# Start-up ordering on the SP queue of the per-head query and key weight loads and their split copies saved to DRAM

A Trainium2 kernel in raw Bass, reviewed for correctness before it was run.

## The reference

~~~python
import numpy as np
import jax
import jax.numpy as jnp
def _softmax(x, axis=-1):
    return jax.nn.softmax(x, axis=axis)
def _gelu(x):
    return jax.nn.gelu(x, approximate=True)
def _silu(x):
    return jax.nn.silu(x)
def _sigmoid(x):
    return jax.nn.sigmoid(x)
def _layernorm(x, axis=-1, eps=1e-05):
    m = jnp.mean(x, axis=axis, keepdims=True)
    v = jnp.var(x, axis=axis, keepdims=True)
    return (x - m) / jnp.sqrt(v + eps)
def _scatter_add(tgt, idx, src, axis=0):
    return tgt.at[idx].add(src)
def _segment_sum(src, seg, n):
    return jax.ops.segment_sum(src, seg, n)
kernel_name = 'mk_flamingo_gated_d1_seqx_r8_0289f3'
def setup_inputs(seed: int=0):
    np.random.seed(seed)
    _w = jnp.asarray
    def _rec_inputs():
        import jax
        import jax.numpy as jnp
        _rk = jax.random.key(seed)
        x = 7.22e-05 + 1 * jax.random.normal(jax.random.fold_in(_rk, 1), (32, 64, 512), jnp.float32)
        _lenS = 64 - jax.random.randint(jax.random.fold_in(_rk, 7), (32,), 0, max(1, 64 // 4) + 1, jnp.int32)
        _lenS2 = 64 - jax.random.randint(jax.random.fold_in(_rk, 8), (32,), 0, max(1, 64 // 4) + 1, jnp.int32)
        _ctx_4096P = jax.random.normal(jax.random.fold_in(_rk, 11), (32, 16, 512), jnp.float32)
        _ctx_4096c = jax.random.dirichlet(jax.random.fold_in(_rk, 511), 0.3 * jnp.ones((16,), jnp.float32), (32, 64))
        _ctx_4096t = jnp.einsum('bsk,bkd->bsd', _ctx_4096c, _ctx_4096P)
        _ctx_4096t = _ctx_4096t * jax.lax.rsqrt(jnp.mean(jnp.square(_ctx_4096t)) + 1e-12) * 0.953939
        ctx_4096 = 4.13588e-05 + 0.999923 * (_ctx_4096t + 0.3 * jax.random.normal(jax.random.fold_in(_rk, 611), (32, 64, 512), jnp.float32))
        fside_Bx32xSxS2_0 = 1.74963e-06 + 0.0200011 * jax.random.normal(jax.random.fold_in(_rk, 13), (32, 32, 64, 64), jnp.float32)
        _validS = jnp.arange(64)[None, :] < _lenS[:, None]
        _validS2 = jnp.arange(64)[None, :] < _lenS2[:, None]
        _causal = jnp.tril(jnp.ones((64, 64), dtype=bool))
        mask_BxSxS2_bk0 = jnp.logical_not(jnp.broadcast_to(_validS2[:, None, :], (32, 64, 64)))
        _g = jax.random.normal(jax.random.fold_in(_rk, 9001), (2, 1), jnp.float32)
        _g = jnp.sign(_g) * jnp.maximum(jnp.abs(_g), 1.0) + (_g == 0) * 1.0
        g_xattn = _g[0]
        g_ffn = _g[1]
        return (x, ctx_4096, fside_Bx32xSxS2_0, mask_BxSxS2_bk0, g_xattn, g_ffn)
    x, ctx_4096, fside_Bx32xSxS2_0, mask_BxSxS2_bk0, g_xattn, g_ffn = _rec_inputs()
    def _L0_xattn_setup():
        import jax, jax.numpy as jnp
        import numpy as np
        B, S, D, H, DH = (2, 128, 512, 32, 128)
        key = jax.random.key(seed)
        ks = jax.random.split(key, 7)
        hidden_q = jax.random.normal(ks[0], (B, S, D), dtype=jnp.float32)
        hidden_kv = jax.random.normal(ks[1], (B, S, D), dtype=jnp.float32)
        attention_mask = jnp.tril(jnp.ones((B, S, S), dtype=bool))
        position_bias = jax.random.normal(ks[2], (B, H, S, S), dtype=jnp.float32) * 0.02
        Wq = jax.random.normal(ks[3], (D, H * DH), dtype=jnp.float32) * 0.02
        Wk = jax.random.normal(ks[4], (D, H * DH), dtype=jnp.float32) * 0.02
        Wv = jax.random.normal(ks[5], (D, H * DH), dtype=jnp.float32) * 0.02
        Wo = jax.random.normal(ks[6], (H * DH, D), dtype=jnp.float32) * 0.02
        return {'hidden_q': hidden_q, 'hidden_kv': hidden_kv, 'attention_mask': attention_mask, 'position_bias': position_bias, 'Wq': Wq, 'Wk': Wk, 'Wv': Wv, 'Wo': Wo}
    _L0_xattn_all = _L0_xattn_setup()
    _L0_xattn_in = {k: v for k, v in _L0_xattn_all.items() if k in ('Wq', 'Wk', 'Wv', 'Wo')}
    del _L0_xattn_all
    def _L0_ffn_setup():
        import jax, jax.numpy as jnp
        import numpy as np
        LORA_RANK = 16
        LORA_ALPHA = 16
        LORA_SCALE = LORA_ALPHA / LORA_RANK
        key = jax.random.key(seed)
        k1, k2, k3, k4, k5 = jax.random.split(key, 5)
        B, S, D_IN, D_OUT, N_LORA, R = (8, 256, 512, 512, 3, LORA_RANK)
        std = 1.0 / np.sqrt(D_IN)
        x = jax.random.normal(k1, (B, S, D_IN), dtype=jnp.float32)
        weight = jax.random.truncated_normal(k2, -3.0, 3.0, (D_OUT, D_IN), dtype=jnp.float32) * std
        bias = jax.random.normal(k3, (D_OUT,), dtype=jnp.float32) * 0.01
        lora_A = jax.random.normal(k4, (N_LORA, R, D_IN), dtype=jnp.float32) * std
        lora_B = jax.random.normal(k5, (N_LORA, D_OUT, R), dtype=jnp.float32) * 0.02
        lora_start_indices = jnp.arange(4, dtype=jnp.int64) * 2
        return {'x': x, 'weight': weight, 'bias': bias, 'lora_A': lora_A, 'lora_B': lora_B, 'lora_start_indices': lora_start_indices}
    _L0_ffn_all = _L0_ffn_setup()
    _L0_ffn_in = {k: v for k, v in _L0_ffn_all.items() if k in ('weight', 'bias', 'lora_A', 'lora_B', 'lora_start_indices')}
    del _L0_ffn_all
    return {'x': x, 'ctx_4096': ctx_4096, 'fside_Bx32xSxS2_0': fside_Bx32xSxS2_0, 'mask_BxSxS2_bk0': mask_BxSxS2_bk0, 'g_xattn': g_xattn, 'g_ffn': g_ffn, 'L0_xattn_Wq': _L0_xattn_in['Wq'], 'L0_xattn_Wk': _L0_xattn_in['Wk'], 'L0_xattn_Wv': _L0_xattn_in['Wv'], 'L0_xattn_Wo': _L0_xattn_in['Wo'], 'L0_ffn_weight': _L0_ffn_in['weight'], 'L0_ffn_bias': _L0_ffn_in['bias'], 'L0_ffn_lora_A': _L0_ffn_in['lora_A'], 'L0_ffn_lora_B': _L0_ffn_in['lora_B'], 'L0_ffn_lora_start_indices': _L0_ffn_in['lora_start_indices']}
def reference(x, ctx_4096, fside_Bx32xSxS2_0, mask_BxSxS2_bk0, g_xattn, g_ffn, L0_xattn_Wq, L0_xattn_Wk, L0_xattn_Wv, L0_xattn_Wo, L0_ffn_weight, L0_ffn_bias, L0_ffn_lora_A, L0_ffn_lora_B, L0_ffn_lora_start_indices):
    import jax
    import jax.numpy as jnp
    def _L0_xattn_ref(hidden_q, hidden_kv, attention_mask, position_bias, Wq, Wk, Wv, Wo):
        import jax, jax.numpy as jnp
        import numpy as np
        B, S, D, H, DH = (2, 128, 512, 32, 128)
        b, lq, _ = hidden_q.shape
        lk = hidden_kv.shape[1]
        h, dh = (H, DH)
        q = (hidden_q @ Wq).reshape(b, lq, h, dh)
        k = (hidden_kv @ Wk).reshape(b, lk, h, dh)
        v = (hidden_kv @ Wv).reshape(b, lk, h, dh)
        scale = 1.0 / jnp.sqrt(jnp.asarray(dh, dtype=q.dtype))
        score = jnp.einsum('bqhd,bkhd->bhqk', q, k) * scale + position_bias
        mask = attention_mask[:, None, :, :]
        neg_inf = jnp.asarray(-jnp.inf, dtype=score.dtype)
        score = jnp.where(mask, score, neg_inf)
        probs = jax.nn.softmax(score, axis=-1)
        probs = jnp.where(mask, probs, jnp.asarray(0, dtype=probs.dtype))
        ctx = jnp.einsum('bhqk,bkhd->bqhd', probs, v).reshape(b, lq, h * dh)
        return ctx @ Wo
    def _L0_ffn_ref(x, weight, bias, lora_A, lora_B, lora_start_indices):
        import jax, jax.numpy as jnp
        import numpy as np
        LORA_RANK = 16
        LORA_ALPHA = 16
        LORA_SCALE = LORA_ALPHA / LORA_RANK
        y = jnp.einsum('bsd,od->bso', x, weight) + bias
        B = x.shape[0]
        seg = jnp.searchsorted(lora_start_indices, jnp.arange(B), side='right') - 1
        adapter_idx = jnp.clip(seg - 1, 0, lora_A.shape[0] - 1)
        A = lora_A[adapter_idx]
        Bw = lora_B[adapter_idx]
        lo = jnp.einsum('bsr,bor->bso', jnp.einsum('bsd,brd->bsr', x, A), Bw) * LORA_SCALE
        use_lora = (seg > 0)[:, None, None]
        return y + jnp.where(use_lora, lo, jnp.zeros((), dtype=y.dtype))
    x = x + jnp.tanh(g_xattn[0]) * _L0_xattn_ref(_layernorm(x, axis=-1), ctx_4096, mask_BxSxS2_bk0, fside_Bx32xSxS2_0, L0_xattn_Wq, L0_xattn_Wk, L0_xattn_Wv, L0_xattn_Wo)
    x = x + jnp.tanh(g_ffn[0]) * _L0_ffn_ref(_layernorm(x, axis=-1), L0_ffn_weight, L0_ffn_bias, L0_ffn_lora_A, L0_ffn_lora_B, L0_ffn_lora_start_indices)
    return x
_drawn_inputs = setup_inputs
def setup_inputs(seed=0):
    import zlib
    import numpy as np
    out = dict(_drawn_inputs(seed))
    spreads = {}
    factors = {'fside_Bx32xSxS2_0': 26.912, 'L0_ffn_bias': 8.0}
    for name, (base, spread) in spreads.items():
        noise = np.random.default_rng([zlib.crc32(name.encode()), seed]).standard_normal(out[name].shape)
        drawn = base * np.exp(spread * noise) if base else spread * noise
        out[name] = jnp.asarray(drawn.astype(out[name].dtype))
    for name, factor in factors.items():
        out[name] = (out[name] * factor).astype(out[name].dtype)
    return out
~~~

## The kernel before

This version failed with a data race:

~~~text
RaceCondition: Single-core race (core 0)
WRITE(raw_q) without proper synchronization with prior op WRITE(raw_q) that updates raw_q_in to 16, but this WRITE only waited on raw_q_in >= 0. Both are SDMA packets (numbered per (queue, engine) ring, over the whole run, in the order their producers registered them): prior is packets on HWDGE queue of Activation (qActDynamicHW) engines 0,1,2,3,4,5,6,7,8,9,10,11,12,13,14,15 (#5 on engine 0); current is packets on HWDGE queue of SP (qSPDynamicHW) engines 0,1,2,3,4,5,6,7,8,9,10,11,12,13,14,15 (#11 on engine 0): different DMA queues, and nothing but a waited semaphore orders packets across queue [cut]
Prior Instruction I-12093 : ACT DMACopy out=[dt.float32@raw_q_set:[[512, 128], [1, 512]]] in=[dt.float32@in_wq_set:[[512, 128], [1, 512]]] queue=qActDynamicHW mode=Copy oob_is_err=True cce_op=AluOpType.bypass single_packet=False ant_dge_precooked=True  update:S[raw_q_in]+=16
Current Instruction I-63 :  SP DMACopy out=[dt.float32@raw_q_set:[[512, 128], [1, 512]]] in=[dt.float32@in_wq_set+65536:[[512, 128], [1, 512]]] queue=qSPDynamicHW mode=Copy oob_is_err=True cce_op=AluOpType.bypass single_packet=False ant_dge_precooked=True  update:S[raw_q_in]+=16
~~~

Parts that the change does not touch are left out, as marked.

~~~python
from contextlib import ExitStack
import numpy as np
import concourse.bass as bass
from concourse import mybir
F32 = mybir.dt.float32
F32R = mybir.dt.float32r
I32 = mybir.dt.int32
U8 = mybir.dt.uint8
ALU = mybir.AluOpType
ACT = mybir.ActivationFunctionType
X = mybir.AxisListType.X
P = 128
NB = 32
S = 64
D = 512
H = 32
DH = 128
NL = 3
R = 16
C = D // P
BLK = 512
BLOCKS = NB * S // BLK
PB = BLK // P
BATCHES = BLK // S
G = 4
GROUPS = BLOCKS * H // G
FIRST_GROUPS = H // G
SLOTS = BLOCKS * H
LAST = SLOTS - 1
OT_BUFS = 5
BIAS_ROW = S
PAIR = 2 * P
SCALE = float(DH) ** -0.5
EPS = 1e-5
MASKED = -1e30
LEAD, FFN = 0, 1
FFN_SUMS, FFN_PIECES, FFN_TURNS, LORA, DENSE = (5, 6), (7, 8, 11, 12), (9, 10, 13, 14), (15, 16), (17, 18, 19, 20)
X_LOAD, LEAD_SUMS, LEAD_PIECES, LEAD_TURNS = 21, (22, 25), (23, 24, 27, 28), (25, 26, 29, 30)
LORA_PIECES = (5, 6)
def turn_at(n):
    b, s = divmod(n, H)
    if n < SLOTS and b > 0 and s in FFN_TURNS:
        return FFN, b - 1, FFN_TURNS.index(s)
    if n < SLOTS and b < BLOCKS - 1 and s in LEAD_TURNS:
        return LEAD, b + 1, LEAD_TURNS.index(s)
    return None
def sums_at(n):
    b, s = divmod(n, H)
    if n < SLOTS and b > 0 and s in FFN_SUMS:
        return FFN, b - 1, FFN_SUMS.index(s)
    if n < SLOTS and b < BLOCKS - 1 and s in LEAD_SUMS:
        return LEAD, b + 1, LEAD_SUMS.index(s)
    return None
def lora_at(n):
    b, s = divmod(n, H)
    return (b - 1, LORA.index(s)) if n < SLOTS and b > 0 and s in LORA else None
def dense_at(n):
    b, s = divmod(n, H)
    return (b - 1, DENSE.index(s)) if n < SLOTS and b > 0 and s in DENSE else None
def piece_at(n):
    b, s = divmod(n, H)
    if n < SLOTS and b == 0 and s in LORA_PIECES:
        return 2 + LORA_PIECES.index(s), "lora", LORA_PIECES.index(s)
    if n < SLOTS and b > 0 and s in FFN_PIECES:
        return 8 * b + FFN_PIECES.index(s), "dense", FFN_PIECES.index(s)
    if n < SLOTS and b < BLOCKS - 1 and s in LEAD_PIECES:
        return 8 * b + 4 + LEAD_PIECES.index(s), "context", LEAD_PIECES.index(s)
    return None
PIECES = 28
def run(norm, b):
    if norm == LEAD:
        return max(2 * b - 1, 0)
    return 2 * b + 2 if b < BLOCKS - 1 else 2 * BLOCKS - 1
def values_at(n):
    if n % G == G - 1 and n < LAST:
        return n // G + 1, (0, 1)
    if n % G == 0 and 0 < n < SLOTS:
        return n // G, (2, 3)
    return None
def output_at(n):
    if n % G in (1, 2) and n > G and n < SLOTS:
        return n // G - 1, (0, 1) if n % G == 1 else (2, 3)
    return None
def jobs_in(n):
    found = []
    if values_at(n):
        found += [("v", values_at(n)[0], t) for t in values_at(n)[1]]
    if output_at(n):
        found += [("o", output_at(n)[0], t) for t in output_at(n)[1]]
    if turn_at(n):
        found += [("turn", *turn_at(n))]
    if lora_at(n):
        found += [("lora", *lora_at(n))]
    if dense_at(n):
        found += [("dense", *dense_at(n))]
    return found
FIRST_JOBS = [("v", 0, t) for t in range(PB)] + [("turn", LEAD, 0, t) for t in range(PB)]
LAST_JOBS = ([("o", GROUPS - 1, t) for t in range(PB)] + [("turn", FFN, BLOCKS - 1, t) for t in range(PB)]
             + [("lora", BLOCKS - 1, p) for p in range(2)] + [("dense", BLOCKS - 1, t) for t in range(PB)])
ALL_JOBS = FIRST_JOBS + [j for n in range(SLOTS) for j in jobs_in(n)] + LAST_JOBS
NUMBER = {j: i for i, j in enumerate(ALL_JOBS)}
ROUNDED = {}
for _j in ALL_JOBS:
    if _j[0] in ("v", "turn"):
        ROUNDED[_j] = len(ROUNDED) + 1
def raw_count(n):
    return n if n <= H - G else n - 2
def flamingo_block(nc, x, ctxt, pair_bias, mask, wq, wk, wv, wo, g_xattn, g_ffn, wf, fbias, lora_a, lora_b,
                   lora_starts, lora_const, out):
    with ExitStack() as ctx:
        def sb(name, shape, dt=F32):
            return ctx.enter_context(nc.sbuf_tensor(name, shape, dt))
        def two(name, shape):
            return [sb(f"{name}_{p}", shape, F32R) for p in ("hi", "lo")]
        def pb(name):
            return ctx.enter_context(nc.psum_tensor(name, [P, 512], F32))
        def sem(name):
            return ctx.enter_context(nc.semaphore(name))
        xt = [two(f"xt{i}", [P, C, BLK]) for i in range(2)]
        ct = [two(f"ct{i}", [P, C, BLK]) for i in range(2)]
        acc = [sb(f"acc{i}", [P, PB, D]) for i in range(2)]
        raw_q, raw_k = sb("raw_q", [P, C, DH]), sb("raw_k", [P, C, DH])
        raw_vo = [sb(f"raw_vo{i}", [P, 512]) for i in range(2)]
        q_both, k_both = (sb(f"w{m}", [P, 2, C, DH], F32R) for m in "qk")
        v_both, o_both = sb("wv", [P, C, 2, G * DH], F32R), sb("wo", [P, G, 2, D], F32R)
        q_w, k_w = ([both[:, p, :, :] for p in range(2)] for both in (q_both, k_both))
        v_w, o_w = ([both[:, :, p, :] for p in range(2)] for both in (v_both, o_both))
        wq_split, wk_split = (nc.dram_tensor(f"w{m}_split", [H, P, 2 * C * DH], F32, kind="Internal").ap()
                              for m in "qk")
        wv_split, wo_split = (nc.dram_tensor(f"w{m}_split", [FIRST_GROUPS * G, P, 2 * D], F32, kind="Internal").ap()
                              for m in "vo")
        qt = two("qt", [P, BLK])
        kt = sb("kt", [P, PB, 2, P], F32R)
        v = two("v", [P, 3, PB, G * DH // 2])
        ot = [two(f"ot{i}", [P, BLK]) for i in range(OT_BUFS)]
        pt = sb("pt", [P, PB, 2, P], F32R)
        raw_bias = [sb(f"raw_bias{i}", [P, 2, PB, S]) for i in range(2)]
        score = sb("score", [P, PB, S])
        attn = sb("attn", [P, BLK])
        prob = sb("prob", [P, PB, S])
        kept_gate = sb("kept_gate", [P, BLOCKS * PB])
        row_max = sb("row_max", [P, PB])
        row_sum = sb("row_sum", [P, PB])
        row_inv = sb("row_inv", [P, PB])
        row_scale = sb("row_scale", [P, PB])
        mask_u8 = sb("mask_u8", [P, BLOCKS * PB, S], U8)
        mask_add = sb("mask_add", [P, PB, S])
        row_kept = sb("row_kept", [P, BLOCKS * PB])
        a_w, b_w = two("a", [P, C, P]), two("b", [P, D])
        lora_u = sb("lora_u", [P, PAIR])
        stage = [sb(f"stage{i}", [P, 512]) for i in range(2)]
        xn = [sb(f"xn{i}", [P, D]) for i in range(2)]
        lo_t = two("lora", [P, 2, PAIR])
        stats = sb("stats", [P, PB, 6])
        mean_var = sb("mean_var", [P, PB, 2])
        var_eps = sb("var_eps", [P, PB])
        minus_half = sb("minus_half", [P, PB])
        rstd = sb("rstd", [P, PB])
        ident = sb("ident", [P, P])
        g_in = sb("g_in", [P, 2])
        gate = sb("gate", [P, 2])
        starts_i = sb("starts_i", [P, 4], I32)
        starts_f = sb("starts_f", [P, 4])
        lconst = sb("lconst", [P, NB + 1])
        seg = sb("seg", [P, NB])
        seg_j = sb("seg_j", [P, NB])
        use = sb("use", [P, NB])
        q_bank, k_bank = pb("q_bank"), pb("k_bank")
        vo_bank = [pb(f"vo_bank{i}") for i in range(2)]
        s_two = ctx.enter_context(nc.psum_tensor("s_two", [P, PB, 2, P], F32))
        pv_two = ctx.enter_context(nc.psum_tensor("pv_two", [P, PB, 2, P], F32))
        turned = pv_two[:, 0, :, :].rearrange("p a (c s) -> p (a c) s", s=S)
        raw_q_in, raw_k_in, mask_in, gate_in, g1_in, starts_in, const_in = (
            sem(f"{m}_in") for m in ("raw_q", "raw_k", "mask", "gate", "g1", "starts", "const"))
        raw_vo_in, stage_in, bias_in, lead_ct_in = (
            [sem(f"{m}_in{i}") for i in range(2)] for m in ("raw_vo", "stage", "bias", "lead_ct"))
        x_in, lead_wv_in, stored = ([sem(f"{m}{i}") for i in range(PB)] for m in ("x_in", "lead_wv_in", "stored"))
        q_ps, k_ps, s_ps, pv_ps, vo_ps = (sem(f"{m}_ps") for m in ("q", "k", "s", "pv", "vo"))
        q_hi, k_hi, vo_hi, pt_hi, ot_hi, wq_hi, wk_hi, wv_hi, wo_hi, stage_hi, lead_ct_hi, lora_hi = (
            sem(f"{m}_hi") for m in ("q", "k", "vo", "pt", "ot", "wq", "wk", "wv", "wo", "stage", "lead_ct", "lora"))
        q_lo, k_lo, pt_lo, ot_lo, wq_lo, wk_lo, wv_lo, wo_lo, stage_lo, lead_ct_lo, lora_lo = (
            sem(f"{m}_lo") for m in ("q", "k", "pt", "ot", "wq", "wk", "wv", "wo", "stage", "lead_ct", "lora"))
        wq_saved, wk_saved, wv_saved, wo_saved, wq_back, wk_back, wv_back, wo_back = (
            sem(f"w{m}_{w}") for w in ("saved", "back") for m in "qkvo")
        vo_free, ot_b, ot_sum, acc_done = sem("vo_free"), sem("ot_b"), sem("ot_sum"), sem("acc_done")
        gate_done, exp_done, var_done, pow_done, bias_done = (
            sem(f"{m}_done") for m in ("gate", "exp", "var", "pow", "bias"))
        score_b_done, score_done, max_done, shift_done, sum_done, inv_done, rscale_done, prob_done = (
            sem(f"{m}_done") for m in ("score_b", "score", "max", "shift", "sum", "inv", "rscale", "prob"))
        stats_done, aggr_done, rstd_done, xn_done = (
            sem(f"{m}_done") for m in ("stats", "aggr", "rstd", "xn"))
        ident_done, zero_done, seg_done, mask_done, kept_done, half_done, row_done, pt_zero, square_done, turn_done = (
            sem(f"{m}_done") for m in ("ident", "zero", "seg", "mask", "kept", "half", "row", "pt_zero", "square", "turn"))
        def parts(pair, *at):
            return [p[at] for p in pair]
        def cols(i, n):
            return slice(i * n, (i + 1) * n)
        def by(bank, n):
            return bank[:, :].rearrange("p (a b) -> p a b", a=n)
        def flat(t):
            return t.rearrange("p a b -> p (a b)")
        def f32(part):
            return part.bitcast(F32)
        def v_at(part, g, t):
            return v[part][:, 0:g % 2 + 2:g % 2 + 1, t, :]
        def wait(eng, done, count):
            if count > 0:
                eng.wait_ge(done, count)
        def bank_of(job):
            return vo_bank[NUMBER[job] % 2]
        def k_part(part):
            return kt[:, :, part, :]
        def mm3(pe, to, left, right, first, last):
            pe.matmul(to, left[0], right[0], start=first, stop=False)
            pe.matmul(to, left[0], right[1], start=False, stop=False)
            return pe.matmul(to, left[1], right[0], start=False, stop=last)
        def both(pe, to, left, right):
            pe.matmul(to, left[0], right, start=True, stop=False)
            return pe.matmul(to[:, 0, :], left[1], right[:, 0], start=False, stop=True)
        block = ctx.enter_context(nc.Block())
        @block.sync
        def _(sp):
            def load(to, src, done):
                sp.dma_start(to, src).then_inc(done, 16)
            def all_of(both):
                return f32(both[:, :, :, :].rearrange("p a b c -> p (a b c)"))
            def head(m):
                if 2 <= m <= H:
                    sp.wait_ge(wq_lo, m)
                    load(wq_split[m - 1], all_of(q_both), wq_saved)
                if m < H:
                    load(flat(raw_q[:, :, :]), wq[m], raw_q_in)
                if 2 <= m <= H:
                    sp.wait_ge(wk_lo, m)
                    load(wk_split[m - 1], all_of(k_both), wk_saved)
                if m < H:
                    load(flat(raw_k[:, :, :]), wk[m], raw_k_in)
            def head_back(n):
                if n == H:
                    sp.wait_ge(wq_saved, 16 * H)
                    sp.wait_ge(wk_saved, 16 * H)
                sp.wait_ge(q_ps, n)
                load(all_of(q_both), wq_split[n % H], wq_back)
                sp.wait_ge(k_ps, n)
                load(all_of(k_both), wk_split[n % H], wk_back)
            def save_pair(n):
                i, g = n % G, n // G
                for k in range(2):
                    if i in (1, 2) and g + 1 < FIRST_GROUPS:
                        c = 2 * (i - 1) + k
                        sp.wait_ge(wv_lo, C * (g + 1) + c + 1)
                        load(wv_split[C * (g + 1) + c], f32(flat(v_both[:, c, :, :])), wv_saved)
                    elif i in (G - 1, 0) and 0 < n <= H:
                        of, h = (g, k) if i == G - 1 else (g - 1, 2 + k)
                        sp.wait_ge(wo_lo, G * of + h + 1)
                        load(wo_split[G * of + h], f32(flat(o_both[:, h, :, :])), wo_saved)
            def pair_back(n):
                i, g = n % G, n // G
                for k in range(2):
                    if i in (1, 2) and FIRST_GROUPS <= g + 1 < GROUPS:
                        c = 2 * (i - 1) + k
                        sp.wait_ge(wv_saved, 16 * C * FIRST_GROUPS)
                        sp.wait_ge(vo_ps, NUMBER["v", g, PB - 1] + 1)
                        load(f32(flat(v_both[:, c, :, :])), wv_split[C * ((g + 1) % FIRST_GROUPS) + c], wv_back)
                    elif i in (G - 1, 0) and n > H:
                        of, h = (g, k) if i == G - 1 else (g - 1, 2 + k)
                        sp.wait_ge(wo_saved, 16 * G * FIRST_GROUPS)
                        sp.wait_ge(vo_ps, NUMBER["o", of - 1, PB - 1] + 1)
                        load(f32(flat(o_both[:, h, :, :])), wo_split[G * (of % FIRST_GROUPS) + h], wo_back)
            def raw_pair(n):
                i, g = n % G, n // G
                for k in range(2):
                    if i in (1, 2) and g + 1 < FIRST_GROUPS:
                        piece = 2 * (i - 1) + k
                        wait(sp, wo_lo, G * (g - 1) + 2 + k + 1 if i == 1 else 0)
                        wait(sp, wv_lo, G * (g + 1) + k + 1 if i == 2 else 0)
                        load(raw_vo[k][:, :], wv[C * (g + 1) + piece], raw_vo_in[k])
                    elif i == G - 1 and n < H:
                        wait(sp, wv_lo, min(G * (g + 1) + 2 + k + 1, G * FIRST_GROUPS))
                        wait(sp, wo_lo, G * (g - 1) + 2 + k + 1)
                        load(raw_vo[k][:, :], wo[G * g + k], raw_vo_in[k])
                    elif i == 0 and 0 < n <= H:
                        sp.wait_ge(wo_lo, G * (g - 1) + k + 1)
                        load(raw_vo[k][:, :], wo[G * (g - 1) + 2 + k], raw_vo_in[k])
            def bias(m):
                wait(sp, score_b_done, 2 * m - 2)
                load(raw_bias[m % 2][:, :, :, :].rearrange("p a b c -> p (a b c)"), pair_bias[m], bias_in[m % 2])
            def piece(z):
                if z >= PIECES:
                    return
                b, s = divmod(z, 8)
                to, done = stage[z % 2], stage_in[z % 2]
                wait(sp, stage_lo, z - 1 if z >= 4 else 0)
                if z == 2:
                    sp.wait_ge(zero_done, 1)
                    sp.dma_start(by(to, C)[:, :, 0:NL * R], lora_a).then_inc(done, 16)
                elif z == 3:
                    sp.wait_ge(zero_done, 2)
                    sp.dma_start(to[0:NL * R, :], lora_b).then_inc(done, 16)
                    sp.dma_start(to[BIAS_ROW:BIAS_ROW + 1, :], fbias).then_inc(done, 16)
                elif s < 4:
                    load(to[:, :], wf[s], done)
                else:
                    load(to[:, :], ctxt[C * (b + 1) + s - 4], done)
            def store(b, t):
                sp.wait_ge(vo_free, NUMBER["dense", b, t] + 1)
                sp.dma_start(out[PB * b + t], acc[b % 2][:, t, :]).then_inc(stored[t], 16)
            for c in range(2):
                load(xn[c][:, :], ctxt[c], lead_ct_in[c])
                load(acc[0][:, c, :], x[c], x_in[c])
            for c in range(2):
                load(stage[c][:, :], ctxt[2 + c], stage_in[c])
                load(acc[0][:, 2 + c, :], x[2 + c], x_in[2 + c])
            sp.dma_start(mask_u8[:, :, :], mask).then_inc(mask_in, 16)
            bias(0)
            bias(1)
            head(1)
            raw_pair(1)
            piece(2)
            piece(3)
            sp.wait_ge(wq_lo, 1)
            load(wq_split[0], all_of(q_both), wq_saved)
            sp.wait_ge(wk_lo, 1)
            load(wk_split[0], all_of(k_both), wk_saved)
            sp.wait_ge(wv_lo, C)
            for c in range(C):
                load(wv_split[c], f32(flat(v_both[:, c, :, :])), wv_saved)
            for n in range(SLOTS):
                b, s = divmod(n, H)
                if n > 0:
                    save_pair(n - 1)
                if n + 2 <= H:
                    head(n + 2)
                if H <= n + 1 < SLOTS:
                    head_back(n + 1)
                    pair_back(n)
                if n % 2 == 0 and 2 <= n < SLOTS - 2:
                    bias(n // 2 + 1)
                if n > 0:
                    raw_pair(n + 1)
                at = piece_at(n)
                if at:
                    piece(at[0] + 2)
                if dense_at(n):
                    store(*dense_at(n))
                if s == X_LOAD and b < BLOCKS - 1:
                    if b == 0:
                        sp.wait_ge(wv_lo, C)
                    for t in range(PB):
                        wait(sp, stored[t], 16 * b)
                        load(acc[(b + 1) % 2][:, t, :], x[PB * (b + 1) + t], x_in[t])
            for t in range(PB):
                store(BLOCKS - 1, t)
            for t in range(PB):
                sp.wait_ge(stored[t], 16 * BLOCKS)
        @block.tensor
        def _(pe):
            def queries(n):
                b = n // H
                if n % H == 0:
                    pe.wait_ge(vo_free, NUMBER["turn", LEAD, b, PB - 1] + 1)
                if n < H:
                    pe.wait_ge(wq_lo, n + 1)
                else:
                    pe.wait_ge(wq_back, 16 * (n - H + 1))
                wait(pe, q_lo, n)
                for c in range(C):
                    mm = mm3(pe, q_bank[:, :], parts(q_w, slice(None), c, slice(None)),
                             parts(xt[b % 2], slice(None), c, slice(None)), c == 0, c == C - 1)
                mm.then_inc(q_ps, 1)
            def keys(n):
                b = n // H
                if n < H:
                    pe.wait_ge(wk_lo, n + 1)
                else:
                    pe.wait_ge(wk_back, 16 * (n - H + 1))
                wait(pe, k_lo, n)
                for c in range(C):
                    mm = mm3(pe, k_bank[:, :], parts(k_w, slice(None), c, slice(None)),
                             parts(ct[b % 2], slice(None), c, slice(None)), c == 0, c == C - 1)
                mm.then_inc(k_ps, 1)
            def context_ready(b):
                if b == 0:
                    pe.wait_ge(lead_ct_lo, 2)
                    pe.wait_ge(stage_lo, 2)
                else:
                    pe.wait_ge(stage_lo, 8 * b)
            def values(g, t):
                job, b = ("v", g, t), g // (H // G)
                if t == 0:
                    if g < FIRST_GROUPS:
                        pe.wait_ge(wv_lo, C * (g + 1))
                    else:
                        pe.wait_ge(wv_back, 16 * C * (g - FIRST_GROUPS + 1))
                    if g % (H // G) == 0:
                        context_ready(b)
                wait(pe, vo_free, NUMBER[job] - 1)
                for c in range(C):
                    mm = mm3(pe, bank_of(job)[:, :], parts(ct[b % 2], slice(None), c, cols(t, P)),
                             parts(v_w, slice(None), c, slice(None)), c == 0, c == C - 1)
                mm.then_inc(vo_ps, 1)
            def output(g, t):
                job = ("o", g, t)
                if t == 0:
                    pe.wait_ge(ot_lo, G * (g + 1))
                    if g < FIRST_GROUPS:
                        pe.wait_ge(wo_lo, G * (g + 1))
                    else:
                        pe.wait_ge(wo_back, 16 * G * (g - FIRST_GROUPS + 1))
                wait(pe, vo_free, NUMBER[job] - 1)
                for h in range(G):
                    mm = mm3(pe, bank_of(job)[:, :], parts(ot[(G * g + h) % OT_BUFS], slice(None), cols(t, P)),
                             parts(o_w, slice(None), h, slice(None)), h == 0, h == G - 1)
                mm.then_inc(vo_ps, 1)
            def main_job(n, k):
                if values_at(n):
                    g, tiles = values_at(n)
                    values(g, tiles[k])
                elif output_at(n):
                    g, tiles = output_at(n)
                    output(g, tiles[k])
            def scores(n):
                pe.wait_ge(q_lo, n + 1)
                pe.wait_ge(k_lo, n + 1)
                wait(pe, score_done, n)
                for m in range(PB):
                    mm = both(pe, s_two[:, m, :, :], parts(qt, slice(None), cols(m, P)), kt[:, m, :, :])
                mm.then_inc(s_ps, 1)
            def attention(n):
                g, h = divmod(n, G)
                pe.wait_ge(vo_free, NUMBER["v", g, PB - 1] + 1)
                pe.wait_ge(pt_lo, n + 1)
                wait(pe, ot_sum, n)
                for t in range(PB):
                    mm = both(pe, pv_two[:, t, :, :], parts(v, slice(None), h // 2 * (1 + g % 2), t, cols(h % 2, DH)), pt[:, t, :, :])
                mm.then_inc(pv_ps, 1)
            def turn(norm, b, t):
                job = ("turn", norm, b, t)
                pe.wait_ge(xn_done, PB * run(norm, b) + t + 1)
                wait(pe, vo_free, NUMBER[job] - 1)
                for c in range(C):
                    mm = pe.transpose(bank_of(job)[:, cols(c, P)], xn[t % 2][:, cols(c, P)], ident[:, :])
                mm.then_inc(vo_ps, 1)
            def lora_inner(b, p):
                job = ("lora", b, p)
                wait(pe, vo_free, max(NUMBER[job] - 1, NUMBER["turn", FFN, b, 2 * p + 1] + 1))
                if b == 0:
                    pe.wait_ge(stage_lo, 4)
                for c in range(C):
                    mm = mm3(pe, bank_of(job)[:, 0:PAIR], parts(a_w, slice(None), c, slice(None)),
                             parts(xt[b % 2], slice(None), c, cols(p, PAIR)), c == 0, c == C - 1)
                mm.then_inc(vo_ps, 1)
            def dense(b, t):
                job = ("dense", b, t)
                if t == 0:
                    pe.wait_ge(stage_lo, 8 * min(b + 1, BLOCKS - 1) + C)
                wait(pe, vo_free, NUMBER[job] - 1)
                f_w = ct[0 if b == BLOCKS - 1 else b % 2]
                for c in range(C):
                    mm3(pe, bank_of(job)[:, :], parts(xt[b % 2], slice(None), c, cols(t, P)),
                        parts(f_w, slice(None), c, slice(None)), c == 0, False)
                pe.wait_ge(lora_lo, 2 * b + t // 2 + 1)
                mm3(pe, bank_of(job)[:, :], parts(lo_t, slice(None), t // 2, cols(t % 2, P)),
                    parts(b_w, slice(None), slice(None)), False, True).then_inc(vo_ps, 1)
            def slot(n):
                if n > 0:
                    queries(n)
                    keys(n)
                    main_job(n, 0)
                    main_job(n, 1)
                if turn_at(n):
                    turn(*turn_at(n))
                if lora_at(n):
                    lora_inner(*lora_at(n))
                if dense_at(n):
                    dense(*dense_at(n))
                scores(n)
                if n > 0:
                    attention(n - 1)
            pe.wait_ge(ident_done, 2)
            for t in range(PB):
                values(0, t)
            keys(0)
            for t in range(PB):
                turn(LEAD, 0, t)
            queries(0)
            for n in range(SLOTS):
                slot(n)
            attention(LAST)
            for t in range(PB):
                output(GROUPS - 1, t)
            for t in range(PB):
                turn(FFN, BLOCKS - 1, t)
            for p in range(2):
                lora_inner(BLOCKS - 1, p)
            for t in range(PB):
                dense(BLOCKS - 1, t)
        @block.scalar
        def _(act):
            def hi(to, src, done, func=ACT.Copy):
                act.activation(to, src, func).then_inc(done, 1)
            def weights_q(m):
                act.wait_ge(raw_q_in, 16 * (m + 1))
                wait(act, q_ps, m)
                wait(act, wq_saved, 16 * m)
                hi(q_w[0][:, :, :], raw_q[:, :, :], wq_hi)
            def weights_k(m):
                act.wait_ge(raw_k_in, 16 * (m + 1))
                wait(act, k_ps, m)
                wait(act, wk_saved, 16 * m)
                hi(k_w[0][:, :, :], raw_k[:, :, :], wk_hi)
            def weights_vo(n):
                i, g = n % G, n // G
                for k in range(2):
                    if i in (1, 2) and g + 1 < FIRST_GROUPS:
                        act.wait_ge(wv_saved, 16 * C * (g + 1))
                        act.wait_ge(raw_vo_in[k], 16 * raw_count(n))
                        act.wait_ge(vo_ps, NUMBER["v", g, PB - 1] + 1)
                        hi(v_w[0][:, 2 * (i - 1) + k, :], raw_vo[k][:, :], wv_hi)
                    elif i in (G - 1, 0) and 0 < n <= H:
                        of = g if i == G - 1 else g - 1
                        wait(act, wo_saved, 16 * G * of)
                        act.wait_ge(raw_vo_in[k], 16 * raw_count(n))
                        if of > 0:
# ... lines 525 to 864 left out
        def _(pool):
            def lo(to, src, of, done):
                pool.tensor_tensor(to, src, f32(of), ALU.subtract).then_inc(done, 1)
            def weights_q(m):
                pool.wait_ge(wq_hi, m + 1)
                lo(q_w[1][:, :, :], raw_q[:, :, :], q_w[0][:, :, :], wq_lo)
            def weights_k(m):
                pool.wait_ge(wk_hi, m + 1)
                lo(k_w[1][:, :, :], raw_k[:, :, :], k_w[0][:, :, :], wk_lo)
            def weights_v(n):
                i, g = n % G, n // G
# ... lines 876 to 969 left out
_OUTS = [((NB, S, D), "float32")]
def kernel(**inputs):
# ... lines 972 to 980 left out
    arrays = {
# ... lines 982 to 996 left out
        "lora_const": _np.concatenate([_np.tile(_np.arange(NB, dtype=_np.float32), (P, 1)),
# ... lines 998 to 1001 left out
    args = [nc.dram_tensor(k, v.shape, _mybir.dt.from_np(v.dtype), kind="ExternalInput").ap()
            for k, v in arrays.items()]
    args.append(nc.dram_tensor("out_0", (BLOCKS * PB, P, D), _mybir.dt.float32, kind="ExternalOutput").ap())
# ... lines 1005 to 1008 left out
~~~

## The change

The kernel splits each head's fp32 weights into high and low float32r parts during the first block, saves both parts to DRAM, and reloads them for the three later blocks. The change makes `head(1)` follow the same rule as every later head: wait until head 0's low part is done, save the split weights, and only then load the next raw weights into `raw_q` and `raw_k`. The separate saves of head 0 further down the preamble become redundant and are removed. The second raw load is thereby ordered behind the first one, which the Activation queue issues.

~~~diff
--- before.py
+++ after.py
@@ -224,14 +224,14 @@
                 sp.dma_start(to, src).then_inc(done, 16)
             def all_of(both):
                 return f32(both[:, :, :, :].rearrange("p a b c -> p (a b c)"))
             def head(m):
-                if 2 <= m <= H:
+                if 1 <= m <= H:
                     sp.wait_ge(wq_lo, m)
                     load(wq_split[m - 1], all_of(q_both), wq_saved)
                 if m < H:
                     load(flat(raw_q[:, :, :]), wq[m], raw_q_in)
-                if 2 <= m <= H:
+                if 1 <= m <= H:
                     sp.wait_ge(wk_lo, m)
                     load(wk_split[m - 1], all_of(k_both), wk_saved)
                 if m < H:
                     load(flat(raw_k[:, :, :]), wk[m], raw_k_in)
@@ -317,12 +317,8 @@
             head(1)
             raw_pair(1)
             piece(2)
             piece(3)
-            sp.wait_ge(wq_lo, 1)
-            load(wq_split[0], all_of(q_both), wq_saved)
-            sp.wait_ge(wk_lo, 1)
-            load(wk_split[0], all_of(k_both), wk_saved)
             sp.wait_ge(wv_lo, C)
             for c in range(C):
                 load(wv_split[c], f32(flat(v_both[:, c, :, :])), wv_saved)
             for n in range(SLOTS):
~~~

## The check

The check is the build for the chip, then a run in the instruction-level simulator with its race detector on. The run must end, and the outputs must be finite and agree with the reference within bounds. The ways it can end:

A. it passes
B. a data race: two accesses to the same memory (SBUF, PSUM or DRAM) that nothing orders, a PSUM bank conflict among them
C. a semaphore race: a wait that different increments can meet, or an increment or clear that is not ordered with a wait and can change what the wait sees
D. deadlock or hang: instructions wait on each other for ever, whether the build finds the cycle, the simulator stops, or the run times out
E. NaN or inf turns up in an output or on the way
F. wrong values: finite, but they differ from the reference by more than the check allows
G. a read of memory that was never written or still holds another tile's data, or an access out of bounds
H. the build refuses the kernel: no space, an operand or instruction that the hardware rules do not allow, or a check of the builder such as low-precision accumulation
I. the chip stops the program with an error

## The review, before the run

**The reported race.** ACT's DMA fills `raw_q` with `wq[0]`, and SP refills it with `wq[1]`. SP now first runs `sp.wait_ge(wq_lo, m)` with m = 1. Pool's `lo` raises `wq_lo` after waiting on `wq_hi`. ACT's `hi` raises `wq_hi` after `act.wait_ge(raw_q_in, 16 * (m + 1))`. The chain covers the earlier DMA write and both reads. The Trainium skill's page "DMA: Bandwidth & Descriptors" says only a completion semaphore orders two DMAs, and the chain passes through one. `raw_k` has the same chain.

**Save counts.** `head` runs for m = 1..32 and saves `wq_split[m - 1]` each time. That is 32 saves, matching `sp.wait_ge(wq_saved, 16 * H)`. Removing the two preamble saves avoids a double count. `weights_q(1)` needs `raw_q_in` 32 and `wq_saved` 16, and `head(1)` supplies both. `wk` is alike.

**Start-up order.** `raw_pair(1)`, `piece(2)` and `piece(3)` now sit behind `wq_lo` 1 and `wk_lo` 1. Their visible consumers are `weights_vo(1)` and the LoRA pieces of slots 5 and 6. Nothing visible for head 0 needs them, so no new cycle appears here.

**raw_vo.** One load per buffer happens at each n = 1..28, then at 31 and 32. `raw_count` gives n, then 29 and 30, so it agrees. Each reload waits for the matching earlier `wv_lo` or `wo_lo`.

**acc[1].** It appears to hold the leading `wv` pieces. The x load at slot 21 waits for `wv_lo` C first, which is safe.

**Reload of the value weights, where block 0 hands over to block 1.** This place deserves the least trust.
- `H // G` gives `FIRST_GROUPS` = 8.
- Values for group 8 start in slot 31, because `values_at(31)` returns group 31 // 4 + 1 = 8, and finish in slot 32.
- For g = 8 the PE runs `pe.wait_ge(wv_back, 16 * C * (g - FIRST_GROUPS + 1))`, which is 64.
- The only visible increments of `wv_back` are in `pair_back`, under `i in (1, 2) and FIRST_GROUPS <= g + 1 < GROUPS`. For group 8 that means n = 29 and n = 30.
- The caller is `if H <= n + 1 < SLOTS:` around `head_back(n + 1)` and `pair_back(n)`, so the first call is `pair_back(31)`.
- `pair_back(31)` has i = 3 and n > H false, so it does nothing. `pair_back(32)` does nothing either.
- The first real value reload is `pair_back(33)`, for group 9.

Group 8 is therefore never reloaded by SP. In slot 31 the PE finishes `queries(31)` and `keys(31)`, then waits in `values(8, 0)` for `wv_back` 64 while the count is 0. SP passes `head_back(32)`, since `q_ps` and `k_ps` reach 32. In iteration 32 it stops at `head_back(33)`, which needs `q_ps` 33 from `queries(32)`, behind the stalled PE. Even past that point, `pair_back(33)` waits on `vo_ps` for `("v", 8, PB - 1)`, a later job of the blocked group 8.

The total is also short. Groups 9..31 give 23 × 64 = 1472, while group 31 waits for 24 × 64 = 1536. Only a hidden DMA on another engine could make this up. The lower bound in `pair_back` admits g + 1 = 8, so SP was meant to do it. ACT's visible conversion stops at `g + 1 < FIRST_GROUPS`.

The output weights do not share this gap. Group 8 of `wo` reloads at n = 35 and 36, both inside the guard.

**Other points.** The eight PSUM banks are all used and fit. The `both` helper keeps each start and accumulate pair consecutive within its bank. Space and operand rules were already accepted, since the previous version reached the simulator. Numerics lie mostly in hidden code. An earlier race in slots 0..30 is the main alternative, because the previous run stopped near the start.

Chances: A 5%, B 9%, C 2%, D 79%, E 1%, F 2%, G 1%, H 1%, I 0%.

Forecast: D

## The result

The version deadlocked.

~~~text
DeadlockException: Deadlock detected!
simulate(): machine quiescent with 10 timeline(s) still parked — deadlock:
  core 0 I-13295: parked on SemWait { wait: SyncWait { sync_type: semaphore, id: 131, ant_name: Some("vo_ps"), wait_mode: sem_ge_imm, wait_value: Some(69), wait_reg: None }, receive_overhead_ns: 8 }
  core 0 I-13297: parked on DeviceAcquire { device: Engine { engine: Activation, component: WAIT_STAGE }, role: OTHER, parts: DeviceParts { mask: 65535, mode: 0 } }
  core 0 I-16784: parked on SemWait { wait: SyncWait { sync_type: semaphore, id: 134, ant_name: Some("vo_hi"), wait_mode: sem_ge_imm, wait_value: Some(41), wait_reg: None }, receive_overhead_ns: 7 }
  core 0 I-16786: parked on DeviceAcquire { device: Engine { engine: DVE, component: WAIT_STAGE }, role: OTHER, parts: DeviceParts { mask: 65535, mode: 0 } }
  core 0 I-16789: parked on DeviceAcquire { device: Engine { engine: DVE, component: WAIT_STAGE }, role: OTHER, parts: DeviceParts { mask: 65535, mode: 0 } }
  core 0 I-21042: parked on SemWait { wait: SyncWait { sync_type: semaphore, id: 174, ant_name: Some("max_done"), wait_mode: sem_ge_imm, wait_value: Some(32), wait_reg: None }, receive_overhead_ns: 35 }
  core 0 I-21044: parked on DeviceAcquire { device: Engine { engine: Pool, component: WAIT_STAGE }, role: OTHER, parts: DeviceParts { mask: 65535, mode: 0 } }
  core 0 I-21046: parked on DeviceAcquire { device: Engine { engine: Pool, component: WAIT_STAGE }, role: OTHER, parts: DeviceParts { mask: 65535, mode: 0 } }
  core 0 I-4101: parked on SemWait { wait: SyncWait { sync_type: semaphore, id: 161, ant_name: Some("wv_back"), wait_mode: sem_ge_imm, wait_value: Some(64), wait_reg: None }, receive_overhead_ns: 12 }
  core 0 I-565: parked on SemWait { wait: SyncWait { sync_type: semaphore, id: 127, ant_name: Some("q_ps"), wait_mode: sem_ge_imm, wait_value: Some(33), wait_reg: None }, receive_overhead_ns: 0 }
  Core 0: PE waits for SP, SP waits for PE.
  Core 0: PE is stuck at I-4101 (EventSemaphore, just before kernel.py:214): wv_back (Sem161) is 0 and must be >= 64. SP I-580 (DMACopy, kernel.py:224) would add 16, but comes 8 instructions after I-565, where SP is stuck; 91 more instructions would add to it.
  Core 0: SP is stuck at I-565 (DMACopy, kernel.py:224): q_ps (Sem127) is 32 and must be >= 33. PE I-4163 (Matmult, kernel.py:216) would add 1, but comes 55 instructions after I-4101, where PE is stuck; 95 more instructions would add to it.
[cut]
~~~

## The repair

A later version passed the same check. Against the failing version:

~~~diff
--- before.py
+++ after.py
@@ -323,34 +323,35 @@
                 load(wv_split[c], f32(flat(v_both[:, c, :, :])), wv_saved)
             for n in range(SLOTS):
                 b, s = divmod(n, H)
                 if n > 0:
                     save_pair(n - 1)
                 if n + 2 <= H:
                     head(n + 2)
                 if H <= n + 1 < SLOTS:
                     head_back(n + 1)
-                    pair_back(n)
+                pair_back(n)
                 if n % 2 == 0 and 2 <= n < SLOTS - 2:
                     bias(n // 2 + 1)
                 if n > 0:
                     raw_pair(n + 1)
                 at = piece_at(n)
                 if at:
                     piece(at[0] + 2)
                 if dense_at(n):
                     store(*dense_at(n))
                 if s == X_LOAD and b < BLOCKS - 1:
                     if b == 0:
                         sp.wait_ge(wv_lo, C)
                     for t in range(PB):
                         wait(sp, stored[t], 16 * b)
                         load(acc[(b + 1) % 2][:, t, :], x[PB * (b + 1) + t], x_in[t])
+            pair_back(SLOTS)
             for t in range(PB):
                 store(BLOCKS - 1, t)
             for t in range(PB):
                 sp.wait_ge(stored[t], 16 * BLOCKS)
         @block.tensor
         def _(pe):
             def queries(n):
                 b = n // H
                 if n % H == 0:
~~~

## Which parts matter

Each of these was run through the same check:

- only the part of the repair at lines 332 to 332 (from `pair_back(n)`) of the failing version: deadlocked, as before
- only the part of the repair at lines 348 to 348 (from `for t in range(PB):`) of the failing version: deadlocked, as before

## Why

**The fault.** SP's slot loop calls the reload of the saved value and output weights only under a guard written for another helper:

`if H <= n + 1 < SLOTS:` around `head_back(n + 1)` and `pair_back(n)`.

With H = 32 and SLOTS = 128 the guard admits n = 31..126. That suits `head_back(n + 1)`, which then covers heads 32..127. `pair_back(n)` takes n itself, and by its own conditions it has work at n = 29 and 30 and at n = 127 and 128. The guard cuts off the first three, and the loop never reaches the fourth.

**Lower end.** Value group 8 is the first group that must come back from DRAM. `pair_back` loads it at n = 29 and 30, where g + 1 = 8. Neither call happens. The PE waits for it with `pe.wait_ge(wv_back, 16 * C * (g - FIRST_GROUPS + 1))`, which is 64.

In code order:
- PE: `values(8, 0)` in slot 31, then `queries(32)` in slot 32, which makes `q_ps` 33.
- SP: `head_back(33)` in iteration 32, which waits for `q_ps` 33, then `pair_back(33)` in iteration 33, the first call that adds to `wv_back`.

The PE stops at its earlier point and SP at its own. Each needs the other's later point. This is the tool's pair: `wv_back (Sem161) is 0 and must be >= 64` and `q_ps (Sem127) is 32 and must be >= 33`.

**Numbers that agree.**
- The tool finds I-580 and 91 more instructions that would add to `wv_back`. That is 92 = 23 groups × 4, so only groups 9..31 are reloaded.
- The jobs numbered before `("v", 8, 0)` are 8 first jobs, 28 value, 28 output and 4 turn jobs, 68 in all. A thread of ACT is parked on `vo_ps` 69, which is that job's completion.
- The value and turn jobs before it number 40, and `vo_hi` is awaited at 41.

**Upper end.** Output group 31 is loaded at n = 127 (h = 0, 1) and n = 128 (h = 2, 3). The guard excludes n = 127, and n = 128 is past the loop. `output(31, 0)` waits for `wo_back` 16 × 4 × 24 = 1536, but the guarded loop issues only 23 × 64 = 1472.

**The change under review.** It did not make this fault. The guard stands in the version before, which failed on a race between two early DMAs. The change removed that race report, and the run got as far as slot 31.

**The repair.** It has two parts, and each alone still deadlocked.
- Dedenting `pair_back(n)` adds n = 29, 30 and 127. That fills `wv_back` and brings `wo_back` to 1504, still 32 short.
- `pair_back(SLOTS)` adds n = 128 and those last 32. Alone it comes after the loop, so the PE in slot 31 is not helped.

Together every group from 8 on has its four loads. The calls newly admitted below n = 29 do nothing by `pair_back`'s own conditions. This is a cure: it issues missing loads and weakens no wait. No repair line is unrelated.

**Not settled.** The messages of the two partial runs are not printed. That the first stopped at `wo_back` follows from the count only.

## On a chip

The chip would hang too: the PE waits on a semaphore whose increments stand behind an SP wait that only the PE's later work can satisfy. This rests on the code and the printed cycle; the Trainium skill's page "Debugging Trainium Hangs" names an unsatisfiable set of semaphore waits among the usual causes of a kernel hang. No run on a chip is shown.

## The review in hindsight

The review chose the right letter and predicted both waits with their values, `wv_back` 64 against 0 and `q_ps` 33. The deciding step was to list the n at which `pair_back` has work for group 8 (29 and 30) and compare them with the guard's first n, 31. Its total of 1472 against 1536 confirmed that a whole group was missing.

It has one real flaw: "The output weights do not share this gap. Group 8 of `wo` reloads at n = 35 and 36, both inside the guard." That holds for the lower end, but only the first group was tested there. The last group, 31, needs n = 127 and n = 128. The guard ends at n = 126 and the loop at n = 127, so `wo_back` is short by 64. The total taken for `wv_back` would have shown this for `wo_back` as well.

A repair drawn from the review alone could have stopped at widening the lower end. The run with only the dedent shows that even removing the guard completely still deadlocks.

## What to carry to other kernels

When one loop guard covers two helpers, list the trips at which each helper has work, and compare both the first and the last of them with the guard and with the loop's range. Total each semaphore's increments over the whole kernel against the largest wait on it; here that finds a shortage of 64 on both `wv_back` and `wo_back`. When a change removes an early failure, read the later phases as code that no run has reached yet.
